# A change to a kernel

A Trainium2 kernel in raw Bass. Each change is traced through the code before it is run; then its result is given, and at the end why.

## The inputs

From the reference program:

~~~python
kernel_name = 'mk_conv_seq_d1_conv_nchw64_c0af1e'
_drawn_inputs = setup_inputs
def setup_inputs(seed: int = 0):
    np.random.seed(seed)
    _w = jnp.asarray
    def _rec_inputs():
        import jax
        import jax.numpy as jnp
        _gk = jax.random.key(seed)
        x = -0.000125 + 0.9999 * jax.random.normal(jax.random.fold_in(_gk, 1), (2, 64, 512, 512), jnp.float32)
        return x
    x = _rec_inputs()
    def _L0_conv_setup():
        import jax, jax.numpy as jnp
        import numpy as np
        from jax import lax
        _REC_LO = np.array([0.23037781330885523, 0.7148465705525415, 0.6308807679295904, -0.02798376941698385, -0.18703481171888114, 0.030841381835986965, 0.032883011666982945, -0.010597401784997278], dtype=np.float32)
        _DEC_LO = _REC_LO[::-1].copy()
        _DEC_HI = (_REC_LO * np.array([-1.0, 1.0] * 4, dtype=np.float32)).copy()
        _FLEN = 8
        _K = 0.1
        _LN_EPS = 1e-05
        def _dwt_last(x):
            pad = [(0, 0)] * (x.ndim - 1) + [(_FLEN - 1, _FLEN - 1)]
            xe = jnp.pad(x, pad, mode='symmetric')[..., 1:]
            L = xe.shape[-1]
            lhs = xe.reshape(-1, 1, L)
            rhs = jnp.stack([jnp.asarray(_DEC_LO[::-1]), jnp.asarray(_DEC_HI[::-1])])[:, None, :]
            y = lax.conv_general_dilated(lhs, rhs, window_strides=(2,), padding='VALID')
            y = y.reshape(x.shape[:-1] + (2, y.shape[-1]))
            return (y[..., 0, :], y[..., 1, :])
        def _dwt_axis(x, axis):
            x = jnp.swapaxes(x, axis, -1)
            a, d = _dwt_last(x)
            return (jnp.swapaxes(a, axis, -1), jnp.swapaxes(d, axis, -1))
        key = jax.random.key(seed)
        k1, k2, k3 = jax.random.split(key, 3)
        B, C, H, W = (2, 64, 512, 512)
        x = jax.random.normal(k1, (B, C, H, W), dtype=jnp.float32)
        conv_w = jax.random.normal(k2, (C, C), dtype=jnp.float32) * (1.0 / np.sqrt(C))
        conv_b = jax.random.normal(k3, (C,), dtype=jnp.float32) * 0.01
        ln_w = jnp.ones((C,), dtype=jnp.float32)
        ln_b = jnp.zeros((C,), dtype=jnp.float32)
        return {'x': x, 'conv_w': conv_w, 'conv_b': conv_b, 'ln_w': ln_w, 'ln_b': ln_b}
    _L0_conv_all = _L0_conv_setup()
    _L0_conv_in = {k: v for k, v in _L0_conv_all.items() if k in ('conv_w', 'conv_b', 'ln_w', 'ln_b', )}
    del _L0_conv_all
    return {
        "x": x,
        "L0_conv_conv_w": _L0_conv_in["conv_w"],
        "L0_conv_conv_b": _L0_conv_in["conv_b"],
        "L0_conv_ln_w": _L0_conv_in["ln_w"],
        "L0_conv_ln_b": _L0_conv_in["ln_b"],
    }
def setup_inputs(seed=0):
    import zlib
    import numpy as np
    out = dict(_drawn_inputs(seed))
    spreads = {'L0_conv_ln_w': (1.0, 0.2), 'L0_conv_ln_b': (0.0, 0.1)}
    factors = {'L0_conv_conv_b': 5.937}
    for name, (base, spread) in spreads.items():
        noise = np.random.default_rng([zlib.crc32(name.encode()), seed]).standard_normal(out[name].shape)
        drawn = base * np.exp(spread * noise) if base else spread * noise
        out[name] = jnp.asarray(drawn.astype(out[name].dtype))
    for name, factor in factors.items():
        out[name] = (out[name] * factor).astype(out[name].dtype)
    return out
~~~

## The kernel

This version passes the check below.

~~~python
from contextlib import ExitStack
import concourse.bass as bass
from concourse import mybir
import numpy as np
F32 = mybir.dt.float32
F32R = mybir.dt.float32r
ALU = mybir.AluOpType
ACT = mybir.ActivationFunctionType
AX = mybir.AxisListType
B, C, H, W = 2, 64, 512, 512
P = 128
NIMG = B * C
TAPS = 8
L = (H + TAPS - 1) // 2
NB = H // P
BW = P // 2 + 3
HALF = P + 3
LAP = 2 * HALF - L
K_GATE = 0.1
LN_EPS = 1e-5
GATE_ONE = 1.0 + 1e-8 / K_GATE ** 2
MB = 88
MSTART = [0, MB, 2 * HALF - MB]
MPAD = L + 2
SEG = [(0, 172), (172, 170), (342, 170)]
SEGLOW = [0, 86, L - MB]
PAIRS = L + 1
RG = 4
TPS = B * RG
STEPS = PAIRS // RG
TRIPS = STEPS // 2
WCOLS = 2 * RG
VB = 4
LOW = P // VB // 2
M_LAG = 3
Z_LAG = 5
LAG = TPS + 6
def filter_bands():
    lo = np.array([0.23037781330885523, 0.7148465705525415, 0.6308807679295904, -0.02798376941698385,
                   -0.18703481171888114, 0.030841381835986965, 0.032883011666982945,
                   -0.010597401784997278], dtype=np.float32)
    hi = (lo * np.array([-1.0, 1.0] * 4, dtype=np.float32))[::-1]
    full = np.zeros((2, L, H), np.float32)
    for f, taps in enumerate((lo, hi)):
        for n in range(L):
            for k in range(TAPS):
                i = 2 * n - (TAPS - 2) + k
                i = -1 - i if i < 0 else 2 * H - 1 - i if i >= H else i
                full[f, n, i] += taps[k]
    bands = np.zeros((P, NB, 2, BW), np.float32)
    for q in range(NB):
        bands[:, q] = full[:, q * BW - 3 * q:q * BW - 3 * q + BW, q * P:(q + 1) * P].transpose(2, 0, 1)
    return bands
def lerp(n):
    s = (n + 0.5) * L / H - 0.5
    i = int(np.floor(s))
    f = s - i
    return i, (0.0 if i < 0 else 1.0 if i + 1 >= L else 1.0 - f), (1.0 if i < 0 else 0.0 if i + 1 >= L else f)
def column_upsampler():
    up = np.zeros((MB, W), np.float32)
    for (w0, n), low in zip(SEG, SEGLOW):
        for w in range(w0, w0 + n):
            i, a, b = lerp(w)
            for k, v in ((i, a), (i + 1, b)):
                if v:
                    up[k - low, w] = v
    return up
def first_row(pair):
    return (8097 * pair - 2000) // 4096
def row_weights():
    f = np.zeros((2, C, PAIRS, 2), np.float32)
    seen = np.zeros(H, int)
    for pair in range(PAIRS):
        for g in range(2):
            h = tile_row(pair) + g
            i, a, b = lerp(h)
            if i + 1 == pair:
                seen[h] += 1
                f[0, :, pair, g], f[1, :, pair, g] = -a, -b
    assert (seen == 1).all()
    return f.reshape(P, 2 * PAIRS)
def tile_row(pair):
    return 0 if pair == 0 else H - 2 if pair == PAIRS - 1 else first_row(pair)
def selectors():
    p = np.arange(P)
    mean = np.zeros((P, TPS // VB, P // VB), np.float32)
    spread = np.zeros((P, TPS, P), np.float32)
    for v in range(TPS // VB):
        for at in (0, LOW):
            mean[p, v, at + 2 * v + p // C] = 1.0 / C
    for t in range(TPS):
        for at in (0, LOW):
            spread[at + P // VB * (t % VB) + 2 * (t // VB) + p // C, t, p] = 1.0
    minus_low = -(p % (P // VB) >= LOW).astype(np.float32)[:, None]
    return mean, spread, minus_low
def build(nc, x, conv_wt, conv_b, ln_w, ln_b, c_bands, c_up, c_rows, c_mean, c_spread, c_low, out):
    m_dram = nc.dram_tensor("m_scratch", (NIMG, MPAD, L), F32, kind="Internal").ap()
    x_img = x.rearrange("b c (q p) w -> (b c) p q w", p=P)
    x_rows_of = x.rearrange("b c h w -> b h c w")
    out_rows_of = out.rearrange("b c h w -> b h c w")
    with ExitStack() as ctx:
        def sb(name, shape, dt=F32):
            return ctx.enter_context(nc.sbuf_tensor(name, shape, dt))
        def sem(name):
            return ctx.enter_context(nc.semaphore(name))
        bands = sb("bands", [P, NB, 2, BW])
        up_in = sb("up_in", [MB, W])
        up_w = sb("up_w", [MB, W], F32R)
        rows_f = sb("rows_f", [P, 2 * PAIRS])
        mean_sel = sb("mean_sel", [P, TPS // VB, P // VB])
        spread_sel = sb("spread_sel", [P, TPS, P], F32R)
        minus_low = sb("minus_low", [P, 1])
        gate_one = sb("gate_one", [P, 1])
        ln_eps = sb("ln_eps", [P, 1])
        zero_row = sb("zero_row", [P, L])
        w_t = sb("w_t", [P, C])
        w_sum = sb("w_sum", [P, 1])
        w_cent = sb("w_cent", [P, C])
        b_rows = sb("b_rows", [P, C])
        b_sum = sb("b_sum", [P, 1])
        b_col = sb("b_col", [P, 1])
        b_cent = sb("b_cent", [P, 1])
        b_scaled = sb("b_scaled", [P, 1])
        lnw_col = sb("lnw_col", [P, 1])
        lnb_col = sb("lnb_col", [P, 1])
        rec = sb("rec", [MB, 2, 3, L])
        resid = sb("resid", [MB, 3, L])
        scaled = sb("scaled", [MB, 3, L])
        x_rows = sb("x_rows", [P, 2, B, RG // 2, 2, W])
        m_out = sb("m_out", [MB, 2, 3, L])
        m_rows = sb("m_rows", [P, 2, B, RG, L])
        w_rows = sb("w_rows", [P, 2, WCOLS, C])
        q_hi = sb("q_hi", [MB, 2, 3, P], F32R)
        q_lo = sb("q_lo", [MB, 2, 3, P], F32R)
        y_sq = sb("y_sq", [P, 2 * VB, W])
        y = sb("y", [P, 2, TPS, W])
        z = sb("z", [P, 2, TPS, W])
        def part(tensor, rows, at, shape):
            dims = [chr(ord("a") + i) for i in range(len(tensor.shape) - 1)]
            flat = tensor[:].rearrange(f"p {' '.join(dims)} -> p ({' '.join(dims)})")
            n = int(np.prod(shape))
            to = [chr(ord("a") + i) for i in range(len(shape))]
            ap = flat[0:rows, at:at + n].rearrange(f"p ({' '.join(to)}) -> p {' '.join(to)}",
                                                   **dict(zip(to[:-1], shape[:-1])))
            return ap, at + n
        x_in, _ = part(y, P, 0, (2, NB, W))
        hfilt, _ = part(x_rows, P, 2 * TPS * W - 2 * NB * 2 * 2 * HALF, (2, NB, 2, 2 * HALF))
        spread_in, _ = part(x_rows, P, 0, (TPS, P))
        sq, _ = part(y_sq, MB, 0, (3, 2, L))
        uv, at = part(z, MB, 0, (2, 3, 2, L))
        det, at = part(z, MB, at, (2, 3, L))
        energy, at = part(z, MB, at, (3, L))
        logd, _ = part(z, MB, at, (3, L))
        var = sb("var", [P, W])
        lvar = sb("lvar", [P, W])
        r_try = sb("r_try", [P, W])
        vr = sb("vr", [P, W])
        vrr = sb("vrr", [P, W])
        rstd = sb("rstd", [P, W])
        r_hi = sb("r_hi", [P, W], F32R)
        r_parts = sb("r_parts", [P, 2, W], F32R)
        banks = ctx.enter_context(nc.psum_tensor("banks", [P, 8, 512], F32))
        bands_in = sem("bands_in")
        const_in = sem("const_in")
        cleared = sem("cleared")
        pads_out = sem("pads_out")
        dve_chain = sem("dve_chain")
        ready = sem("ready")
        x_landed = [sem(f"x_landed{i}") for i in range(2)]
        m_stored = [sem(f"m_stored{i}") for i in range(2)]
        h_done = sem("h_done")
        h_act = sem("h_act")
        h_dve = sem("h_dve")
        folded = sem("folded")
        w_done = sem("w_done")
        uv_done = sem("uv_done")
        sq_done = sem("sq_done")
        det_done = sem("det_done")
        energy_done = sem("energy_done")
        log_done = sem("log_done")
        rec_done = sem("rec_done")
        resid_done = sem("resid_done")
        scaled_done = sem("scaled_done")
        m_done = sem("m_done")
        xr_landed = [[sem(f"xr_landed{i}{b}") for b in range(B)] for i in range(2)]
        mr_landed = [[sem(f"mr_landed{i}{b}") for b in range(B)] for i in range(2)]
        z_stored = [sem(f"z_stored{b}") for b in range(B)]
        wr_done = sem("wr_done")
        q_done = sem("q_done")
        qhi_done = sem("qhi_done")
        q_copied = sem("q_copied")
        y_done = sem("y_done")
        ysq_done = sem("ysq_done")
        y_copied = sem("y_copied")
        v_done = sem("v_done")
        var_done = sem("var_done")
        lvar_done = sem("lvar_done")
        rtry_done = sem("rtry_done")
        vr_done = sem("vr_done")
        vrr_done = sem("vrr_done")
        rstd_done = sem("rstd_done")
        rhi_done = sem("rhi_done")
        r_done = sem("r_done")
        bc_done = sem("bc_done")
        norm_done = sem("norm_done")
        relu_done = [sem(f"relu_done{b}") for b in range(B)]
        NCONST = 10
        WREADY = 1
        block = ctx.enter_context(nc.Block())
        def h_bank(col_block):
            pair = banks[:, 2 * (col_block % 2):2 * (col_block % 2) + 2, 0:2 * HALF]
            return pair.rearrange("p h (f n) -> p h f n", f=2)
        def w_bank(row_block):
            return banks[0:MB, 4 + 2 * (row_block % 2):6 + 2 * (row_block % 2), 0:L]
        def q_bank(t):
            return banks[0:MB, t % 2, 0:3 * P].rearrange("p (s m) -> p s m", s=3)
        def y_bank(t):
            return banks[:, 2 + t % 4, :]
        v_bank = banks[:, 6, :]
        def z_tile(k):
            return z[:, k // TPS % 2, k % TPS, :]
        bc_bank = banks[:, 7, :]
        @block.sync
        def _(sp):
            def load_image(i, u):
                sp.dma_start(x_in[:, u], x_img[i]).then_inc(x_landed[u], 16)
            sp.dma_start(bands[:], c_bands).then_inc(bands_in, 16)
            load_image(0, 0)
            for dst, src in ((up_in[:], c_up), (rows_f[:], c_rows),
                             (mean_sel[:], c_mean), (spread_in, c_spread), (minus_low[:], c_low)):
                sp.dma_start(dst, src).then_inc(const_in, 16)
            sp.dma_start(w_t[:], bass.AP(conv_wt.tensor, 0, [[0, 2], [C, C], [1, C]])).then_inc(const_in, 16)
            for col, src in ((b_col, conv_b), (lnw_col, ln_w), (lnb_col, ln_b)):
                sp.dma_start(col[:], bass.AP(src.tensor, 0, [[0, 2], [1, C], [1, 1]])).then_inc(const_in, 16)
            sp.dma_start(b_rows[:], bass.AP(conv_b.tensor, 0, [[0, P], [1, C]])).then_inc(const_in, 16)
            sp.wait_ge(cleared, 1)
            sp.dma_start(m_dram[:, 0, :], zero_row[:]).then_inc(pads_out, 16)
            sp.dma_start(m_dram[:, MPAD - 1, :], zero_row[:]).then_inc(pads_out, 16)
            load_image(1, 1)
            def store_m(i2, u):
                sp.wait_ge(m_done, 2 * i2 + u + 1)
                for k, at, rows, n in ((0, 0, MB, 0), (1, 0, P - MB, MB),
                                       (1, HALF - MB, L - MB - P, P), (2, 0, MB, L - MB)):
                    sp.dma_start(m_dram[2 * i2 + u, 1 + n:1 + n + rows, :],
                                 m_out[at:at + rows, u, k, :]).then_inc(m_stored[u], 16)
            def images(p, store=True):
                for u in range(2):
                    sp.wait_ge(h_done, 8 * p + NB * u - NB)
                    load_image(2 * p + u, u)
                    if store:
                        store_m(p - M_LAG, u)
            for p in range(1, M_LAG):
                images(p, store=False)
            with sp.Fori(M_LAG, NIMG // 2) as p:
                images(p)
            def load_x(step, u, t):
                b, r = t // RG, t % RG
                pair = RG * step + r
                low = tile_row(pair) if isinstance(step, int) else first_row(pair)
                if not (isinstance(step, int) and step < 2):
                    sp.wait_ge(y_done, TPS * step - 2 * TPS + t + 1)
                sp.dma_start(x_rows[r % 2 * C:(r % 2 + 1) * C, u, b, r // 2],
                             x[b, :, bass.ds(low, 2), :]).then_inc(xr_landed[u][b], 16)
            def load_m(step, u, b):
                if not (isinstance(step, int) and step < 2):
                    sp.wait_ge(q_done, TPS * step - 2 * TPS + RG * b + RG)
                for s in range(2):
                    src = m_dram[b * C:(b + 1) * C, bass.ds(RG * step + s, RG), :]
                    sp.dma_start(m_rows[s * C:(s + 1) * C, u, b], src).then_inc(mr_landed[u][b], 16)
            for t in range(RG):
                load_x(0, 0, t)
            sp.wait_ge(pads_out, 32)
            for u in range(2):
                sp.wait_ge(m_stored[u], 4 * 16 * (C // 2))
            for u in range(2):
                load_m(u, u, 0)
            for i2 in range(NIMG // 2 - M_LAG, NIMG // 2 - 1):
                for u in range(2):
                    store_m(i2, u)
            sp.wait_ge(w_done, 3 * (NIMG - 1))
            for t in range(RG, TPS):
                load_x(0, 0, t)
            sp.wait_ge(w_done, 3 * NIMG)
            for t in range(TPS):
                load_x(1, 1, t)
            for u in range(2):
                store_m(NIMG // 2 - 1, u)
            for u in range(2):
                sp.wait_ge(m_stored[u], 4 * 16 * (NIMG // 2))
            for u in range(2):
                load_m(u, u, 1)
            def step(n, u):
                for t in range(TPS):
                    if t % RG == 0:
                        load_m(n, u, t // RG)
                    load_x(n, u, t)
            for n in range(2, 6):
                step(n, n % 2)
            with sp.Fori(3, TRIPS) as p:
                for u in range(2):
                    step(2 * p + u, u)
            step(STEPS - 1, 0)
        @block.gpsimd
        def _(pool):
            def store_z(step, u, j):
                b, r = j % B, j // B
                t = RG * b + r
                pool.wait_ge(relu_done[b], 16 * RG * step + 16 * (r + 1))
                if not (isinstance(step, int) and step == 0 and r == 0):
                    pool.wait_ge(z_stored[b], 32 * RG * step + 32 * r)
                low, halves = first_row(RG * step + r), (0, 1)
                if isinstance(step, int):
                    low = tile_row(RG * step + r)
                    if RG * step + r == PAIRS - 1:
                        halves = (1,)
                for g in halves:
                    pool.dma_start(out[b, :, bass.ds(low + g, 1), :].rearrange("c h w -> c (h w)"),
                                   z[g * C:(g + 1) * C, u, t, :]).then_inc(z_stored[b], 32 // len(halves))
            def step(n, u):
                for j in range(TPS):
                    store_z(n, u, j)
            step(0, 0)
            step(1, 1)
            with pool.Fori(1, TRIPS) as p:
                for u in range(2):
                    step(2 * p + u, u)
            step(STEPS - 1, 0)
            for b in range(B):
                pool.wait_ge(z_stored[b], 32 * PAIRS)
        @block.tensor
        def _(pe):
            def h_filters(i2, u, first=False):
                pe.wait_ge(x_landed[u], 16 * i2 + 16)
                for q in range(NB):
                    if not (first and q < 2):
                        done = 8 * i2 + NB * u + q - 1
                        pe.wait_ge(h_act, done)
                        pe.wait_ge(h_dve, done)
                    o = h_bank(q)
                    for k in range(NB):
                        n = 64 * (k % 2)
                        last = nc.tensor.matmul(o[:, k // 2, :, n:n + BW], x_in[:, u, k, q * P:(q + 1) * P],
                                                bands[:, k], start=(k % 2 == 0), stop=(k % 2 == 1),
                                                skip_group_check=True)
                    last.then_inc(h_done, 1)
            def w_filters(i2, u, first=False):
                pe.wait_ge(folded, 2 * i2 + u + 1)
                for k in range(3):
                    if not (first and k < 2):
                        done = 6 * i2 + 3 * u + k - 1
                        pe.wait_ge(uv_done, done)
                    o = w_bank(3 * u + k)
                    for f in range(2):
                        for q in range(NB):
                            last = nc.tensor.matmul(o[:, f, 64 * q:64 * q + BW],
                                                    hfilt[:, u, q, 1 - f, MSTART[k]:MSTART[k] + MB],
                                                    bands[:, q, f, :], start=(q == 0), stop=(q == NB - 1),
                                                    skip_group_check=True)
                    last.then_inc(w_done, 1)
            pe.wait_ge(bands_in, 16)
            h_filters(0, 0, first=True)
            h_filters(0, 1)
            w_filters(0, 0, first=True)
            h_filters(1, 0)
            w_filters(0, 1)
            with pe.Fori(1, NIMG // 2 - 1) as p:
                h_filters(p, 1)
                w_filters(p, 0)
                h_filters(p + 1, 0)
                w_filters(p, 1)
            h_filters(NIMG // 2 - 1, 1)
            w_filters(NIMG // 2 - 1, 0)
            w_filters(NIMG // 2 - 1, 1)
            def conv_m(p, k):
                p, k = p + k // (2 * TPS), k % (2 * TPS)
                u, b, r = k // TPS, k % TPS // RG, k % RG
                if r == 0:
                    pe.wait_ge(mr_landed[u][b], 2 * 16 * p + 2 * 16)
                if k % TPS == 0:
                    pe.wait_ge(wr_done, 2 * p + u + 1)
                if not (isinstance(p, int) and p == 0 and k < 2):
                    pe.wait_ge(q_copied, 2 * TPS * p + k - 1)
                for s in range(3):
                    last = nc.tensor.matmul(q_bank(k)[:, s, :], m_rows[:, u, b, r, SEGLOW[s]:SEGLOW[s] + MB],
                                            w_rows[:, u, 2 * r:2 * r + 2, :].rearrange("p g c -> p (g c)"),
                                            start=True, stop=True)
                last.then_inc(q_done, 1)
            def conv_x_ready(p, k):
                u, b, r = k // TPS, k % TPS // RG, k % RG
                if r == 0:
                    pe.wait_ge(xr_landed[u][b], 16 * RG * p + 16 * RG)
                if not (isinstance(p, int) and p == 0 and k < 4):
                    pe.wait_ge(y_copied, 2 * TPS * p + k - 2)
            def conv_x(k):
                u, b, r = k // TPS, k % TPS // RG, k % RG
                for g in range(2):
                    for t in range(2):
                        rows = slice(t * C, (t + 1) * C)
                        nc.tensor.matmul(y_bank(k + t)[g * C:(g + 1) * C, :], w_cent[rows, :],
                                         x_rows[rows, u, b, r // 2, g, :],
                                         start=True, stop=False, skip_group_check=True)
            def up(p, k):
                o = y_bank(k)
                pe.wait_ge(q_copied, 2 * TPS * p + k + 1)
                for s, (w0, n) in enumerate(SEG):
                    for part in (q_hi, q_lo):
                        last = nc.tensor.matmul(o[:, w0:w0 + n], part[:, k % 2, s, :], up_w[:, w0:w0 + n],
                                                start=False, stop=(s == 2 and part is q_lo), skip_group_check=True)
                last.then_inc(y_done, 1)
            def variances(p, k):
                u, v = (k % (2 * TPS)) // TPS, k % TPS // VB
                pe.wait_ge(ysq_done, 2 * TPS * p + k + VB)
                if v == 0 and not (isinstance(p, int) and p == 0 and k < TPS):
                    pe.wait_ge(var_done, 2 * p + k // TPS)
                for t in range(VB):
                    rows = slice(P // VB * t, P // VB * (t + 1))
                    last = nc.tensor.matmul(v_bank[rows, :], mean_sel[:, v, :], y_sq[:, (k + t) % (2 * VB), :],
                                            start=(v == 0), stop=(v == TPS // VB - 1))
                last.then_inc(v_done, 1)
            def spread(p, k, first=False):
                u, t = (k % (2 * TPS)) // TPS, k % TPS
                if t == 0:
                    pe.wait_ge(r_done, 2 * p + k // TPS + 1)
                if not (first and k < 1):
                    pe.wait_ge(norm_done, 2 * TPS * p + k)
                nc.tensor.matmul(bc_bank, spread_sel[:, t, :], r_parts[:, u, :],
                                 start=True, stop=True).then_inc(bc_done, 1)
            def trip(p, first=False, last=False):
                tiles = TPS if last else 2 * TPS
                for k in range(tiles):
                    if k % VB == 2 and not (first and k == 2):
                        variances(p, k - 2 - VB)
                    if k % 2 == 0:
                        conv_x_ready(p, k)
                    if not (last and k == tiles - 1):
                        conv_m(p, k + 1)
                    if k % 2 == 0:
                        conv_x(k)
                    if not (first and k < LAG):
                        spread(p, k - LAG, first)
                    up(p, k)
            pe.wait_ge(ready, WREADY)
            for bank_user in (h_act, h_dve):
                pe.wait_ge(bank_user, NB * NIMG)
            pe.wait_ge(uv_done, 3 * NIMG)
            conv_m(0, 0)
            trip(0, first=True)
            with pe.Fori(1, TRIPS) as p:
                trip(p)
            trip(TRIPS, last=True)
            variances(TRIPS, TPS - VB)
            for k in range(TPS - LAG, TPS):
                spread(TRIPS, k)
        @block.scalar
        def _(act):
            nc.scalar.preload_act_table_set("natural_log_exp_and_others")
            act.wait_ge(cleared, 1)
            def copy_h(i2, u, q):
                act.wait_ge(h_done, 8 * i2 + NB * u + q + 1)
                if q == 0 and not (isinstance(i2, int) and i2 == 0):
                    act.wait_ge(w_done, 6 * i2 + 3 * u - 3)
                nc.scalar.copy(hfilt[:, u, q, :, 0:HALF], h_bank(q)[:, 0]).then_inc(h_act, 1)
            def copy_uv(i2, u, k):
                act.wait_ge(w_done, 6 * i2 + 3 * u + k + 1)
                if k == 0 and not (isinstance(i2, int) and i2 == 0):
                    act.wait_ge(det_done, 2 * i2 + u - 1)
                    act.wait_ge(sq_done, 2 * i2 + u - 1)
                nc.scalar.copy(uv[:, u, k], w_bank(3 * u + k)).then_inc(uv_done, 1)
            def squares(i2, u):
                act.wait_ge(uv_done, 6 * i2 + 3 * u + 3)
                if not (isinstance(i2, int) and i2 == 0 and u == 0):
                    act.wait_ge(energy_done, 2 * i2 + u)
                nc.scalar.activation(sq, uv[:, u], ACT.Square, scale=1.0 / K_GATE).then_inc(sq_done, 1)
            def log(i2, u):
                act.wait_ge(energy_done, 2 * i2 + u + 1)
                if not (isinstance(i2, int) and i2 == 0 and u == 0):
                    act.wait_ge(rec_done, 2 * i2 + u)
                nc.scalar.activation(logd, energy, ACT.Ln, bias=gate_one[0:MB, :]).then_inc(log_done, 1)
            def exp(i2, u):
                act.wait_ge(log_done, 2 * i2 + u + 1)
                if not (isinstance(i2, int) and i2 == 0):
                    act.wait_ge(m_done, 2 * i2 + u - 1)
                nc.scalar.activation(rec[:, u], logd, ACT.Exp, scale=-1.0).then_inc(rec_done, 1)
            def step(i2, u, before=True, after=True):
                n2, b2, v = i2 + u, i2 - 1 + u, 1 - u
                for q in range(NB):
                    if after:
                        copy_h(n2, v, q)
                    if before and q == 1:
                        squares(b2, v)
                for k in range(3):
                    copy_uv(i2, u, k)
                    if before and k == 0:
                        log(b2, v)
                    if before and k == 1:
                        exp(b2, v)
            for q in range(NB):
                copy_h(0, 0, q)
            step(0, 0, before=False)
            step(0, 1)
            step(1, 0)
            step(1, 1)
            with act.Fori(2, NIMG // 2 - 1) as p:
                step(p, 0)
                step(p, 1)
            step(NIMG // 2 - 1, 0)
            step(NIMG // 2 - 1, 1, after=False)
            squares(NIMG // 2 - 1, 1)
            log(NIMG // 2 - 1, 1)
            exp(NIMG // 2 - 1, 1)
            def copy_q(p, k):
                act.wait_ge(q_done, 2 * TPS * p + k + 1)
                if not (isinstance(p, int) and p == 0 and k < 2):
                    act.wait_ge(y_done, 2 * TPS * p + k - 1)
                nc.scalar.copy(q_hi[:, k % 2], q_bank(k)).then_inc(qhi_done, 1)
            def square_y(p, k):
                act.wait_ge(y_done, 2 * TPS * p + k + 1)
                if k % VB == 0 and not (isinstance(p, int) and p == 0 and k < 2 * VB):
                    act.wait_ge(v_done, 2 * TPS // VB * p + k // VB - 1)
                nc.scalar.activation(y_sq[:, k % (2 * VB), :], y_bank(k), ACT.Square, bias=b_cent[:]
                                     ).then_inc(ysq_done, 1)
                if not (isinstance(p, int) and p == 0):
                    act.wait_ge(norm_done, 2 * TPS * p + k - 2 * TPS + 1)
                nc.scalar.activation(y[:, k // TPS, k % TPS, :], y_bank(k), ACT.Identity, scale=lnw_col[:],
                                     bias=b_scaled[:]).then_inc(y_copied, 1)
            def first_rsqrt(n, u, first):
                act.wait_ge(v_done, TPS // VB * n + TPS // VB)
                if not first:
                    act.wait_ge(rstd_done, n)
                nc.scalar.activation(lvar[:], v_bank, ACT.Ln, bias=ln_eps[:]).then_inc(lvar_done, 1)
                act.wait_ge(lvar_done, n + 1)
                nc.scalar.activation(r_try[:], lvar[:], ACT.Exp, scale=-0.5).then_inc(rtry_done, 1)
            def trip(p, first=False, last=False):
                tiles = TPS if last else 2 * TPS
                for k in range(tiles):
                    if not (last and k == tiles - 1):
                        copy_q(p, k + 1)
                    if k % TPS == 2 and not (first and k == 2):
                        first_rsqrt(2 * p + k // TPS - 1, 1 - k // TPS, first)
                    if k >= 1:
                        square_y(p, k - 1)
                    elif not first:
                        square_y(p - 1, 2 * TPS - 1)
            act.wait_ge(ready, WREADY)
            copy_q(0, 0)
            trip(0, first=True)
            with act.Fori(1, TRIPS) as p:
                trip(p)
            trip(TRIPS, last=True)
            square_y(TRIPS, TPS - 1)
            first_rsqrt(STEPS - 1, 0, False)
        @block.vector
        def _(dve):
            nc.vector.memset(gate_one[:], GATE_ONE)
            nc.vector.memset(ln_eps[:], LN_EPS)
            nc.vector.memset(zero_row[:], 0.0).then_inc(cleared, 1)
            def copy_h(i2, u, q):
                dve.wait_ge(h_done, 8 * i2 + NB * u + q + 1)
                if q == 0 and not (isinstance(i2, int) and i2 == 0):
                    dve.wait_ge(w_done, 6 * i2 + 3 * u - 3)
                nc.vector.tensor_copy(hfilt[:, u, q, :, HALF:2 * HALF], h_bank(q)[:, 1]).then_inc(h_dve, 1)
            def fold(i2, u):
                dve.wait_ge(h_act, 8 * i2 + NB * u + NB)
                dve.wait_ge(h_dve, 8 * i2 + NB * u + NB)
                both = hfilt[:, u, :, :, HALF:HALF + LAP]
                nc.vector.tensor_tensor(both, both, hfilt[:, u, :, :, HALF - LAP:HALF], ALU.add).then_inc(folded, 1)
            def detail(i2, u):
                dve.wait_ge(uv_done, 6 * i2 + 3 * u + 3)
                if not (isinstance(i2, int) and i2 == 0):
                    dve.wait_ge(scaled_done, 2 * i2 + u - 1)
                nc.vector.tensor_tensor(det[:, u], uv[:, u, :, 0, :], uv[:, u, :, 1, :], ALU.add).then_inc(det_done, 1)
            def energies(i2, u):
                dve.wait_ge(sq_done, 2 * i2 + u + 1)
                if not (isinstance(i2, int) and i2 == 0 and u == 0):
                    dve.wait_ge(resid_done, 2 * i2 + u)
                nc.vector.tensor_tensor(energy, sq[:, :, 0, :], sq[:, :, 1, :], ALU.add).then_inc(energy_done, 1)
            def gate(i2, u, part):
                n = 2 * i2 + u + 1
                if part == 0:
                    dve.wait_ge(rec_done, n)
                    nc.vector.scalar_tensor_tensor(resid[:], energy, GATE_ONE, rec[:, u],
                                                   ALU.add, ALU.mult).then_inc(resid_done, 1)
                if part == 1:
                    dve.wait_ge(resid_done, n)
                    dve.wait_ge(det_done, n)
                    nc.vector.scalar_tensor_tensor(scaled[:], resid[:], -2.0, det[:, u],
                                                   ALU.add, ALU.mult).then_inc(scaled_done, 1)
                if part == 2:
                    dve.wait_ge(scaled_done, n)
                    if not (isinstance(i2, int) and i2 == 0):
                        dve.wait_ge(m_stored[u], 4 * 16 * i2)
                    nc.vector.tensor_tensor(m_out[:, u], scaled[:], rec[:, u], ALU.mult).then_inc(m_done, 1)
            def step(i2, u, before=True, after=True):
                n2, b2, v = i2 + u, i2 - 1 + u, 1 - u
                two_before = not (isinstance(i2, int) and i2 == 0)
                for q in range(NB):
                    if after:
                        copy_h(n2, v, q)
                    if two_before and q == 1:
                        gate(i2 - 1, u, 0)
                    if before and q == 2:
                        energies(b2, v)
                if after:
                    fold(n2, v)
                if before:
                    detail(b2, v)
                if two_before:
                    gate(i2 - 1, u, 1)
                    gate(i2 - 1, u, 2)
            for q in range(NB):
                copy_h(0, 0, q)
            fold(0, 0)
            dve.wait_ge(const_in, 16 * NCONST)
            nc.vector.tensor_copy(spread_sel[:], spread_in)
            nc.vector.tensor_copy(up_w[:], up_in[:])
            nc.vector.reduce_sum(w_sum[:], w_t[:], AX.X)
            nc.vector.reduce_sum(b_sum[:], b_rows[:], AX.X).then_inc(dve_chain, 1)
            dve.wait_ge(dve_chain, 1)
            nc.vector.scalar_tensor_tensor(w_cent[:], w_sum[:].to_broadcast([P, C]), -1.0 / C, w_t[:],
                                           ALU.mult, ALU.add)
            nc.vector.scalar_tensor_tensor(b_cent[:], b_sum[:], -1.0 / C, b_col[:], ALU.mult, ALU.add
                                           ).then_inc(dve_chain, 1)
            dve.wait_ge(dve_chain, 2)
            nc.vector.tensor_tensor(b_scaled[:], b_cent[:], lnw_col[:], ALU.mult).then_inc(ready, 1)
            step(0, 0, before=False)
            step(0, 1)
            step(1, 0)
            step(1, 1)
            with dve.Fori(2, NIMG // 2 - 1) as p:
                step(p, 0)
                step(p, 1)
            step(NIMG // 2 - 1, 0)
            step(NIMG // 2 - 1, 1, after=False)
            for part in range(3):
                gate(NIMG // 2 - 1, 0, part)
            energies(NIMG // 2 - 1, 1)
            detail(NIMG // 2 - 1, 1)
            for part in range(3):
                gate(NIMG // 2 - 1, 1, part)
            def row_weights_of(p, u, first=False):
                if not first:
                    dve.wait_ge(q_done, 2 * TPS * p + TPS * u - TPS)
                f = rows_f[:, bass.ds((2 * p + u) * WCOLS, WCOLS)]
                nc.vector.tensor_tensor(w_rows[:, u], f.unsqueeze(2).to_broadcast([P, WCOLS, C]),
                                        w_cent[:].unsqueeze(1).to_broadcast([P, WCOLS, C]),
                                        ALU.mult).then_inc(wr_done, 1)
            def relu(p, k):
                dve.wait_ge(norm_done, 2 * TPS * p + k + 1)
                zt = z_tile(k)
                nc.vector.tensor_scalar(zt, zt, lnb_col[:], 0.0, ALU.add, ALU.max
                                        ).then_inc(relu_done[k % TPS // RG], 16)
            def split_q(p, k):
                dve.wait_ge(qhi_done, 2 * TPS * p + k + 1)
                if not (isinstance(p, int) and p == 0 and k < 2):
                    dve.wait_ge(y_done, 2 * TPS * p + k - 1)
                nc.vector.tensor_tensor(q_lo[:, k % 2], q_bank(k), q_hi[:, k % 2].bitcast(F32),
                                        ALU.subtract).then_inc(q_copied, 1)
            def read_variance(n, u, first):
                dve.wait_ge(lvar_done, n + 1)
                if not first:
                    dve.wait_ge(vr_done, n)
                nc.vector.tensor_scalar(var[:], v_bank, LN_EPS, None, ALU.add).then_inc(var_done, 1)
            def newton(n, part):
                if part == 0:
                    dve.wait_ge(rtry_done, n + 1)
                    dve.wait_ge(var_done, n + 1)
                    nc.vector.tensor_tensor(vr[:], var[:], r_try[:], ALU.mult).then_inc(vr_done, 1)
                if part == 1:
                    dve.wait_ge(vr_done, n + 1)
                    nc.vector.scalar_tensor_tensor(vrr[:], vr[:], -0.5, r_try[:],
                                                   ALU.mult, ALU.mult).then_inc(vrr_done, 1)
                if part == 2:
                    dve.wait_ge(vrr_done, n + 1)
                    nc.vector.scalar_tensor_tensor(rstd[:], vrr[:], 1.5, r_try[:],
                                                   ALU.add, ALU.mult).then_inc(rstd_done, 1)
            def split_r(n, u, part):
                if part == 0:
                    dve.wait_ge(rstd_done, n + 1)
                    if not (isinstance(n, int) and n == 0):
                        dve.wait_ge(r_done, n)
                    nc.vector.tensor_copy(r_hi[:], rstd[:]).then_inc(rhi_done, 1)
                if part == 1:
                    dve.wait_ge(rhi_done, n + 1)
                    if not (isinstance(n, int) and n < 2):
                        dve.wait_ge(bc_done, TPS * (n - 1))
                    nc.vector.scalar_tensor_tensor(r_parts[:, u, :], r_hi[:].bitcast(F32), minus_low[:], rstd[:],
                                                   ALU.mult, ALU.add).then_inc(r_done, 1)
            def normalise(p, k):
                k2, step = k % (2 * TPS), 2 * p + k // TPS
                dve.wait_ge(bc_done, 2 * TPS * p + k + 1)
                dve.wait_ge(y_copied, 2 * TPS * p + k + 1)
                if not (isinstance(step, int) and step < 2):
                    dve.wait_ge(z_stored[k2 % TPS // RG], 32 * RG * step + 32 * (k2 % RG + 1) - 32 * 2 * RG)
                nc.vector.tensor_tensor(z_tile(k), bc_bank, y[:, k2 // TPS, k2 % TPS, :], ALU.mult).then_inc(norm_done, 1)
            def trip(p, first=False, last=False):
                tiles = TPS if last else 2 * TPS
                for k in range(tiles):
                    u, at = k // TPS, k % TPS
                    n = 2 * p + u - 1
                    stats = not (first and k < TPS)
                    if not (last and k == tiles - 1):
                        split_q(p, k + 1)
                    if stats and at == 2:
                        read_variance(n, 1 - u, first)
                    if stats and at == 4:
                        split_r(n, 1 - u, 0)
                    if k >= LAG:
                        normalise(p, k - LAG)
                    elif not first:
                        normalise(p - 1, k - LAG + 2 * TPS)
                    if stats and at == 2:
                        newton(n, 0)
                        newton(n, 1)
                    if stats and at == 3:
                        newton(n, 2)
                    if stats and at == 4:
                        split_r(n, 1 - u, 1)
                    if at == 1 and not last:
                        row_weights_of(p + u, 1 - u, first and u == 0)
                    if k >= LAG:
                        relu(p, k - LAG)
                    elif not first:
                        relu(p - 1, k - LAG + 2 * TPS)
            row_weights_of(0, 0, first=True)
            split_q(0, 0)
            trip(0, first=True)
            trip(1)
            with dve.Fori(2, TRIPS) as p:
                trip(p)
            trip(TRIPS, last=True)
            read_variance(STEPS - 1, 0, False)
            for part in range(3):
                newton(STEPS - 1, part)
            for part in range(2):
                split_r(STEPS - 1, 0, part)
            for k in range(TPS - LAG, TPS):
                normalise(TRIPS, k)
                relu(TRIPS, k)
_INS = ['x', 'L0_conv_conv_w', 'L0_conv_conv_b', 'L0_conv_ln_w', 'L0_conv_ln_b']
_OUTS = [((B, C, H, W), 'float32')]
def kernel(**inputs):
    import numpy as _np
    import concourse.bacc as _bacc
    from concourse import mybir as _mybir
    from concourse.bass_utils import run_bass_kernel_spmd as _run
    nc = _bacc.Bacc("TRN2", target_bir_lowering=False, num_devices=1)
    arrays, args = {}, []
    given = [(name, inputs[name]) for name in _INS]
    given[1] = ("conv_w_transposed", _np.asarray(given[1][1]).T)
    mean, spread, minus_low = selectors()
    given += [("bands", filter_bands()), ("up", column_upsampler()), ("rows", row_weights()),
              ("mean", mean), ("spread", spread), ("minus_low", minus_low)]
    for name, a in given:
        a = _np.ascontiguousarray(a)
        arrays[f"in_{name}_dram"] = a
        args.append(nc.dram_tensor(f"in_{name}_dram", a.shape, _mybir.dt.from_np(a.dtype), kind="ExternalInput").ap())
    for i, (shape, dtype) in enumerate(_OUTS):
        dt = _mybir.dt.from_np(_np.dtype(dtype))
        args.append(nc.dram_tensor(f"out_{i}_dram", shape, dt, kind="ExternalOutput").ap())
    build(nc, *args)
    r = _run(nc, [arrays], core_ids=[0])
    got = tuple(r.results[0][f"out_{i}_dram"] for i in range(len(_OUTS)))
    return got[0]
~~~

## The check

Each version is built for the chip and then run in the instruction-level simulator with its race detector on. The run must end, and the outputs must be finite and agree with the reference within bounds. A version can fail by a data race, a semaphore race, a deadlock, NaN or inf, wrong values, a read of memory that it has not written, or a refusal by the build. The simulator fills memory that was never written with NaN and refuses most reads of bytes that still belong to an earlier tile. The race detector takes semaphore waits and drains, with what follows from them, as order. Queue order serves between TensorE's matmuls and transposes, except in the row-tile case below; on another engine it does not order a compute instruction's write after an earlier compute instruction's read, whatever the distance. It also counts as data races, when nothing orders them, two engines on one PSUM bank and 32-partition quadrant, reads included; two matmuls from different row tiles of one tiling mode into one bank and quadrant; and two Pool instructions in which different Q7 cores both read or both write the same 16 partitions, the cores being counted from each operand's start partition. A wait on an engine's compute instruction covers its earlier compute instructions. Most reads of SBUF or PSUM bytes last written under another tensor's name are refused, padding included.

## Change 1, to the kernel above

~~~diff
--- before.py
+++ after.py
@@ -184,7 +184,7 @@
         m_done = sem("m_done")
         xr_landed = [[sem(f"xr_landed{i}{b}") for b in range(B)] for i in range(2)]
         mr_landed = [[sem(f"mr_landed{i}{b}") for b in range(B)] for i in range(2)]
-        z_stored = [sem(f"z_stored{b}") for b in range(B)]
+        z_stored = [[sem(f"z_stored{g}{b}") for b in range(B)] for g in range(2)]
         wr_done = sem("wr_done")
         q_done = sem("q_done")
         qhi_done = sem("qhi_done")
@@ -302,20 +302,19 @@
             step(STEPS - 1, 0)
         @block.gpsimd
         def _(pool):
+            def store_row(g, pair, b, u, t):
+                low = tile_row(pair) if isinstance(pair, int) else first_row(pair)
+                pool.dma_start(out[b, :, bass.ds(low + g, 1), :].rearrange("c h w -> c (h w)"),
+                               z[g * C:(g + 1) * C, u, t, :]).then_inc(z_stored[g][b], 16)
             def store_z(step, u, j):
                 b, r = j % B, j // B
-                t = RG * b + r
-                pool.wait_ge(relu_done[b], 16 * RG * step + 16 * (r + 1))
-                if not (isinstance(step, int) and step == 0 and r == 0):
-                    pool.wait_ge(z_stored[b], 32 * RG * step + 32 * r)
-                low, halves = first_row(RG * step + r), (0, 1)
-                if isinstance(step, int):
-                    low = tile_row(RG * step + r)
-                    if RG * step + r == PAIRS - 1:
-                        halves = (1,)
-                for g in halves:
-                    pool.dma_start(out[b, :, bass.ds(low + g, 1), :].rearrange("c h w -> c (h w)"),
-                                   z[g * C:(g + 1) * C, u, t, :]).then_inc(z_stored[b], 32 // len(halves))
+                t, pair = RG * b + r, RG * step + r
+                pool.wait_ge(relu_done[b], 16 * pair + 16)
+                store_row(1, pair, b, u, t)
+                if not (isinstance(pair, int) and pair == 0):
+                    if not (isinstance(pair, int) and pair == 1):
+                        pool.wait_ge(z_stored[1][b], 16 * pair - 16)
+                    store_row(0, pair - 1, b, u if r else 1 - u, t - 1 if r else t + RG - 1)
             def step(n, u):
                 for j in range(TPS):
                     store_z(n, u, j)
@@ -326,7 +325,8 @@
                     step(2 * p + u, u)
             step(STEPS - 1, 0)
             for b in range(B):
-                pool.wait_ge(z_stored[b], 32 * PAIRS)
+                pool.wait_ge(z_stored[0][b], 16 * (PAIRS - 1))
+                pool.wait_ge(z_stored[1][b], 16 * PAIRS)
         @block.tensor
         def _(pe):
             def h_filters(i2, u, first=False):
@@ -690,7 +690,8 @@
                 dve.wait_ge(bc_done, 2 * TPS * p + k + 1)
                 dve.wait_ge(y_copied, 2 * TPS * p + k + 1)
                 if not (isinstance(step, int) and step < 2):
-                    dve.wait_ge(z_stored[k2 % TPS // RG], 32 * RG * step + 32 * (k2 % RG + 1) - 32 * 2 * RG)
+                    for stored in z_stored:
+                        dve.wait_ge(stored[k2 % TPS // RG], 16 * RG * step + 16 * (k2 % RG + 1) - 16 * 2 * RG)
                 nc.vector.tensor_tensor(z_tile(k), bc_bank, y[:, k2 // TPS, k2 % TPS, :], ALU.mult).then_inc(norm_done, 1)
             def trip(p, first=False, last=False):
                 tiles = TPS if last else 2 * TPS
~~~

### Trace

1. The diff, hunk by hunk.
   - `z_stored` changes from one semaphore per batch to `z_stored[g][b]`, four in place of two.
   - Pool's `store_z` is split. `store_row` issues one 64-partition store, adding 16 to `z_stored[g][b]`. For each pair, half 1 is stored at once and half 0 of the previous pair afterwards. The wait ahead of every pair's stores is gone, and a wait on `z_stored[1][b]` stands between the two new stores.
   - The final Pool wait becomes two per batch, 16·(PAIRS−1) and 16·PAIRS.
   - DVE's `normalise` waits on both halves' semaphores before rewriting a `z` tile.

2. Constants: L = (512+7)//2 = 259, PAIRS = 260, RG = 4, TPS = 8, STEPS = 65, TRIPS = 32. Steps 0 and 1 are static, `Fori(1, 32)` covers steps 2 to 63, and step 64 is static. Two extra semaphores are a small growth. Each store is DRAM from SBUF on Pool's queue with no cast, the operand form used before.

3. Which rows overlap? 260 pairs give 520 rows for 512. `first_row` advances by 8097/4096, about 1.977, so some neighbours share a row. Pair 0 writes rows 0 and 1. Pair 1 starts at (8097−2000)//4096 = 1 and writes rows 1 and 2. Row 1 has s = 1.5·259/512 − 0.5 = 0.259, so i = 0 and i+1 = 1: pair 1 owns it, and half 1 of pair 0 leaves a value there that must be overwritten. In general half 0 of pair n must land after half 1 of pair n−1 wherever the two share a row.

4. Tile and row indices of the delayed store. For r > 0 the source is `u`, `t - 1`; for r = 0 it is `1 - u`, `t + RG - 1`, which is r = 3 of the preceding step in the other half of `z`. At pair 8 (step 2, u = 0) that gives slot 1, r = 3, which is pair 7. At pair 256 (step 64, u = 0) it gives slot 1, r = 3 of step 63, pair 255. These agree.

5. The ends. At pair 0 only half 1 goes out. At pair 259 half 1 goes to row 511, then half 0 of pair 258 goes to `first_row(258)` = 2087026//4096 = 509. Half 0 of pair 259 is never stored, and row 510 comes from half 1 of pair 258, as before. Totals per batch are 259 stores of half 0 and 260 of half 1, matching 16·259 and 16·260. Those final waits are for full totals, so they are sound.

6. Is there a deadlock through the delay? `normalise` of pair n asks for 16·(n−7) on each semaphore, hence half 0 of pair n−8. That store is issued in Pool's turn for pair n−7, which needs only `relu_done` for pair n−7, already earlier in DVE's stream. Pool's own wait asks for pair−2's half 1, issued two turns earlier. Nothing waits on a later event.

7. Does the relu wait cover the delayed store's data? At pair n, `relu_done[b]` is at least 16n+16, and DVE's relus for that batch come in pair order, so pair n−1's tile is finished too. A wait on an engine's compute instruction covers its earlier compute instructions. Writers of `z` are covered on the read side.

8. What does the new wait guarantee? The lines are `store_row(1, pair, b, u, t)`, then `pool.wait_ge(z_stored[1][b], 16 * pair - 16)`, then `store_row(0, pair - 1, ...)`. The intended meaning is that half 1 of pairs 0 to pair−2 has landed, so that half 0 of pair−1 may overwrite the shared row. Can other increments meet the threshold?
   - Pair 0, batch 0: half 1 issued, no wait.
   - Pair 1: half 1 issued, no wait on `z_stored` since pair is 1, then half 0 of pair 0 issued.
   - Pair 2: half 1 issued, then the wait for 16. Three stores adding to `z_stored[1][0]` can be in flight: pairs 0, 1 and 2, together worth 48. The wait means pair 0's 16, but pair 1's or pair 2's increments can supply them.
   - After it, half 0 of pair 1 goes to row 1, the row that half 1 of pair 0 writes.

9. Does anything else order these stores? Between issues there are only waits on `relu_done[b]`. Those follow `norm_done`, `bc_done` and `y_copied`; `normalise` waits on `z_stored` only from step 2 and then only for pair n−8. For pairs 0, 1 and 2 there is no landing wait at all. Does one Pool queue order them? The Trainium skill's DMA page states that completion is not ordered between DMAs, that each of up to 16 engines posts its own +1, and that with two DMAs in flight on one semaphore a wait for the first's count can pass before the first has landed. So Pool's queue closes nothing.

10. A middle trip, pair 100: the previous turn waited for 16·98, meaning pairs 0 to 97. Pairs 98 and 99 may be outstanding when pair 100's half 1 is issued; then the wait asks 16·99 with three contributors in flight. The ambiguity recurs at every pair. The removed line `pool.wait_ge(z_stored[b], 32 * RG * step + 32 * r)` demanded the full total of everything issued, before any new issue, so no later increment could stand in for an earlier one.

11. DVE's waits suffer the same way. On `z_stored[1]`, pair n−8's count could be filled while later half-1 stores run, although Pool's waits usually lie well past it. For `z_stored[0][b]`, Pool has no intermediate wait at all, so half 0 stores of several pairs (n−8 up to n−2) may be in flight when `normalise` asks for 16·(n−7). That partial count is met by whichever of them posts first, and the `z` tile of pair n−8 could be rewritten while still being read.

12. Weighing. Indices, totals and liveness hold. The fault is in counting: partial thresholds on semaphores shared by several in-flight DMAs, first at pair 2 of batch 0 and then throughout. Consequent memory races on `out` row 1 and on `z` tiles follow from the same ambiguity, but the wait itself is what different increments can meet, on every schedule in which the stores are not mutually ordered. The forecast is a semaphore race, with a data race as the second possibility.

Verdict before the run: it fails with a semaphore race (chance of passing: 8 in 100).

### Result

The version failed with a semaphore race.

~~~text
SemaphoreRace: Pool (I-594) waits for semaphore $134 z_stored10 >= 16, which can be met by Pool (I-582) (incremented it to 16) and also by Pool (I-592) (incremented it to 48): on hardware the wait may pass after either.
~~~

## Trying a fix

Step 8 found it: Pool's wait for `z_stored10` >= 16 means I-582, yet I-592 (reaching 48) is already issued. Step 11 finds the same slip on `z_stored[0][b]`. Each semaphore needs all its issued stores landed before its next store, which also makes DVE's partial waits sound.

~~~diff
--- before.py
+++ after.py
@@ -311,8 +311,10 @@
                 t, pair = RG * b + r, RG * step + r
                 pool.wait_ge(relu_done[b], 16 * pair + 16)
+                if not (isinstance(pair, int) and pair == 0):
+                    pool.wait_ge(z_stored[1][b], 16 * pair)
                 store_row(1, pair, b, u, t)
                 if not (isinstance(pair, int) and pair == 0):
                     if not (isinstance(pair, int) and pair == 1):
-                        pool.wait_ge(z_stored[1][b], 16 * pair - 16)
+                        pool.wait_ge(z_stored[0][b], 16 * pair - 16)
                     store_row(0, pair - 1, b, u if r else 1 - u, t - 1 if r else t + RG - 1)
             def step(n, u):
~~~

Before pair n's half 1, pairs 0 to n-1 make 16n; before half 0 of n-1, pairs 0 to n-2 make 16n-16. Both are full totals of what was issued, so later increments follow the counted ones. The first wait also orders the shared `out` row. The risk is a wrong count or a cycle, but every counted store is issued earlier in Pool's stream, so both look unlikely. Chance of passing: 93 in 100.

The patched version passed the check.

The run confirms that both Pool counts are unambiguous, and that DVE's partial waits hold; nothing ran on a chip. The patch cures the fault but adds order: half 1 of pair n now waits for half 1 of pair n-1, and half 0 of pair n-1 for half 0 of pair n-2, two overlaps the change had allowed. The demand is per semaphore: with semaphores alternating by pair, each wait placed ahead of the next store on the same semaphore and DVE's waits split to match, two such stores could still be in flight. No run tested either wait alone.

## Why change 1 failed

Among these equal increments, one that a wait does not count is safe only if it is ordered after the wait or after the increments counted. The Trainium skill's DMA page supports this: completion is not FIFO, and a later DMA's partial increments can fill a count. Before the change, a full-total wait ahead of each pair's stores gave that order. A chip could be harmed: pair 0's meaningless half 1 could land last on row 1 (not run).

The trace in hindsight. Step 8 decided it, and step 9 ruled out queue order.

Step 6 has one false phrase: the turn for pair n−7 "needs only `relu_done` for pair n−7". Before it stores half 0 of pair n−8 it also waits, from n = 9 on, for `z_stored[1][b]` to reach 16·(n−8), which is the wait that the step's next sentence describes. That wait concerns stores already issued, so the absence of a deadlock stands.

Step 11's second fault, DVE waiting on `z_stored[0][b]` with several half 0 stores in flight, is not named by the message. The patched version lacks it: `pool.wait_ge(z_stored[0][b], 16 * pair - 16)` precedes each half 0 store from pair 1 on, so later increments follow the counted ones. Harm to `z` was not run.

To carry over. When a wait for all issued DMAs is loosened to leave some in flight, count the stores that can add to that semaphore before the wait passes; those ordered after the wait are safe. A threshold below their total names no particular store unless the uncounted ones are ordered after the counted ones, as when at most one is outstanding per semaphore.
